# A change to a kernel

A Trainium2 kernel in Tile for eight cores. Each change is traced through the code before it is run; then its result is given, and at the end why.

## The inputs

From the reference program:

~~~python
kernel_name = 'mk_seq_postln_d1_jaxref_r8_66d5f3'
~~~

The reference program's inputs, by name, type and shape, before any split over the cores:

~~~text
L0_attn_x: bfloat16 [2, 2048, 128]
L0_attn_ln_gamma: bfloat16 [128]
L0_attn_ln_beta: bfloat16 [128]
L0_attn_in_proj_w: bfloat16 [512, 128]
L0_attn_conv_w: bfloat16 [256, 1, 4]
L0_attn_conv_b: bfloat16 [256]
L0_attn_x_proj_w: bfloat16 [96, 256]
L0_attn_dt_proj_w: bfloat16 [256, 64]
L0_attn_dt_proj_b: bfloat16 [256]
L0_attn_A_log: bfloat16 [256, 16]
L0_attn_D: bfloat16 [256]
L0_attn_out_proj_w: bfloat16 [128, 256]
L0_ffn_Wg: bfloat16 [128, 8]
L0_ffn_bg: bfloat16 [8]
L0_ffn_W1: bfloat16 [8, 128, 512]
L0_ffn_b1: bfloat16 [8, 512]
L0_ffn_W2: bfloat16 [8, 512, 128]
L0_ffn_b2: bfloat16 [8, 128]
~~~

## The kernel

This version passes the check below.

~~~python
import numpy as np
import ml_dtypes
import concourse.bass as bass
import concourse.tile as tile
from concourse import mybir
F32 = mybir.dt.float32
BF = mybir.dt.bfloat16
HF = mybir.dt.float16
ACTF = mybir.ActivationFunctionType
ALU = mybir.AluOpType
ALL8 = [list(range(8))]
def input_shard_spec():
    return {"L0_attn_x": ("core_a", None, None)}
def _tables():
    un = np.zeros((128, 4, 2, 128))
    red = np.zeros((128, 4, 2, 128))
    for b in range(2):
        for c in range(4):
            for h in range(2):
                for a in range(16):
                    for nh in range(2):
                        src = b * 64 + c * 16 + a
                        dst = nh * 64 + b * 32 + h * 16 + a
                        un[src, c, h, dst] = 1
                        red[dst, c, h, src] = 1
    first = np.zeros((128, 512))
    sb = np.zeros((128, 2), np.float32)
    first[:, 0:128] = np.eye(128)
    first[:, 128:256] = 2 * np.eye(128)
    first[:, 256:320] = np.vstack([np.eye(64), np.eye(64)])
    first[:, 384:512] = np.eye(128)
    first[127, 384:512] -= 1
    sb[:127, 0] = 1
    sb[127, 1] = 1
    bf = ml_dtypes.bfloat16
    return first.astype(bf), sb, un.reshape(128, 1024).astype(bf), red.reshape(128, 1024).astype(bf)
def kernel(tc, ins, outs):
    nc = tc.nc
    I = {k.replace("L0_attn_", "").replace("L0_ffn_", "f_"): v for k, v in ins.items()}
    I = {k: v[tuple(slice(None) for _ in v.shape)] for k, v in I.items()}
    out = outs[0][:, :, :]
    first_np, sb_np, un_np, red_np = _tables()
    t_sb = nc.inline_tensor(sb_np, name="t_sb")
    t_first = nc.inline_tensor(first_np, name="t_first")
    t_un = nc.inline_tensor(un_np, name="t_un")
    t_red = nc.inline_tensor(red_np, name="t_red")
    t_mask = nc.inline_tensor(np.array([[0.0], [1.0], [1.0], [1.0]], np.float32), name="t_mask")
    pid = nc.sync.partition_id()
    c = pid % 4
    from contextlib import ExitStack
    with ExitStack() as st:
        W = st.enter_context(tc.tile_pool(name="w", bufs=1))
        S = st.enter_context(tc.tile_pool(name="s", bufs=1))
        R = st.enter_context(tc.tile_pool(name="r", bufs=2))
        D = st.enter_context(tc.tile_pool(name="dr", bufs=1, space=bass.MemoryType.DRAM))
        PA = st.enter_context(tc.tile_pool(name="pa", bufs=2, space=bass.MemoryType.PSUM))
        PB = st.enter_context(tc.tile_pool(name="pb", bufs=2, space=bass.MemoryType.PSUM))
        PC = st.enter_context(tc.tile_pool(name="pc", bufs=1, space=bass.MemoryType.PSUM))
        PD = st.enter_context(tc.tile_pool(name="pd", bufs=2, space=bass.MemoryType.PSUM))
        PE_ = st.enter_context(tc.tile_pool(name="pe", bufs=1, space=bass.MemoryType.PSUM))
        xt = S.tile([128, 4, 128], BF, name="xt")
        xh = S.tile([12, 128], BF, name="xh")
        tab = W.tile([128, 512], BF, name="tab")
        sbt = W.tile([128, 2], F32, name="sbt")
        w1p = W.tile([128, 8, 512], HF, name="w1p")
        pre = W.tile([128, 2], F32, name="pre")
        eps6 = W.tile([128, 1], F32, name="eps6")
        identb, id2, redA, shift = tab[:, 0:128], tab[:, 128:256], tab[:, 256:384], tab[:, 384:512]
        win = W.tile([128, 2, 2, 128], BF, name="win")
        cw = W.tile([128, 2, 4], BF, name="cw")
        vec = W.tile([128, 8], BF, name="vec")
        xpw = W.tile([96, 256], BF, name="xpw")
        dtw = W.tile([128, 2, 64], BF, name="dtw")
        opw = W.tile([128, 256], BF, name="opw")
        alog = W.tile([128, 8], BF, name="alog")
        unw = W.tile([128, 8, 128], BF, name="unw")
        redw = W.tile([128, 8, 128], BF, name="redw")
        maskt = W.tile([128, 1], F32, name="maskt")
        w1 = W.tile([128, 8, 512], BF, name="w1")
        w2 = W.tile([128, 8, 4, 128], BF, name="w2")
        b2 = W.tile([128, 8, 128], BF, name="b2")
        wg = W.tile([128, 8], BF, name="wg")
        bgt = W.tile([1, 8], BF, name="bgt")
        bgf = W.tile([1, 8], F32, name="bgf")
        wgf = W.tile([128, 8], F32, name="wgf")
        warm = W.tile([128, 512], BF, name="warm")
        identh = W.tile([128, 128], HF, name="identh")
        identf = W.tile([128, 128], F32, name="identf")
        xperm = W.tile([96, 96], BF, name="xperm")
        vecf = W.tile([128, 8], F32, name="vecf")
        ones_b = W.tile([128, 128], BF, name="ones_b")
        ones_f = W.tile([1, 128], F32, name="ones_f")
        nhalf = W.tile([128, 8], F32, name="nhalf")
        none8 = W.tile([128, 8], F32, name="none8")
        dg = W.tile([128, 8, 128], BF, name="dg")
        wz = W.tile([128, 2, 128], HF, name="wz")
        xpt = W.tile([128, 2, 96], BF, name="xpt")
        dtt = W.tile([64, 2, 128], BF, name="dtt")
        owt = W.tile([128, 2, 128], BF, name="owt")
        A = W.tile([128, 8], F32, name="A")
        st6 = S.tile([128, 5, 6], F32, name="st6")
        mv = S.tile([128, 5, 2], F32, name="mv")
        rstd = S.tile([128, 5], F32, name="rstd")
        hT = S.tile([128, 4, 131], HF, name="hT")
        uc = S.tile([128, 2, 4, 128], HF, name="uc")
        sz = S.tile([128, 2, 4, 128], BF, name="sz")
        xd = S.tile([96, 512], HF, name="xd")
        dd = S.tile([128, 4, 2, 2, 128], BF, name="dd")
        uD = S.tile([128, 2, 4, 128], BF, name="uD")
        NA = 3
        ab = [S.tile([128, 8, 514], F32, name=f"ab{i}") for i in range(NA)]
        dbb = [S.tile([128, 8, 514], BF, name=f"dbb{i}") for i in range(2)]
        hsb = [S.tile([128, 8, 514], BF, name=f"hsb{i}") for i in range(2)]
        bcb = [S.tile([128, 2, 8, 512], HF, name=f"bcb{i}") for i in range(2)]
        zt = ab[2][:, 0:2, 2:514]
        xn = bcb[1][:, 0, 0:2, :].rearrange("p j t -> p (j t)")[:, 0:640].rearrange("p (k t) -> p k t", k=5)
        wconv = bcb[1][:, 1, 0:2, :].rearrange("p h (k d) -> p h k d", k=4)
        rc = [S.tile([128, 2, 2, 128], BF, name=f"rc{k}") for k in range(4)]
        bcd = [D.tile([32, 8, 128], HF, name=f"bcd{k}") for k in range(4)]
        yr = [S.tile([128, 256], BF, name=f"yr{k}") for k in range(4)]
        ev = [S.tile([128, 8, 128], BF, name=f"ev{k}") for k in range(4)]
        x1 = S.tile([128, 4, 128], F32, name="x1")
        x1T = S.tile([128, 4, 128], HF, name="x1T")
        acc = S.tile([128, 4, 128], F32, name="acc")
        wgt = S.tile([128, 4, 8], F32, name="wgt")
        fo = S.tile([128, 4, 128], BF, name="fo")
        shared = [t[:] for t in rc + bcd + yr + ev]
        EN = mybir.EngineType
        with tc.collective(replica_groups=ALL8, shared_outs=shared, sems=16) as cc, tc.manual_schedule(
            engines={EN.Pool, EN.DVE, EN.Activation, EN.PE, EN.SP}
        ):
            sm = cc.sems
            x = I["x"]
            ap = bass.AP
            nc.scalar.dma_start(out=cw[:], in_=I["conv_w"].rearrange("(h p) o k -> p h (o k)", p=128))
            nc.scalar.dma_start(out=tab[:], in_=t_first[:, :])
            nc.scalar.dma_start(out=win[:].rearrange("p q h m -> p (q h) m"), in_=I["in_proj_w"].rearrange("(g p) m -> p g m", p=128))
            v0 = x[0, bass.ds(c * 128, 128), :]
            nc.sync.dma_start(
                out=xt[:], in_=ap(v0.tensor, v0.offset, [[128, 128], [512 * 128, 4], [1, 128]], runtime_checks=v0.runtime_checks)
            )
            vh = x[0, bass.ds(c * 128 + 509, 3), :]
            nc.sync.dma_start(
                out=xh[3:12, :], in_=ap(vh.tensor, vh.offset, [[512 * 128, 3], [128, 3], [1, 128]], runtime_checks=vh.runtime_checks)
            )
            nc.sync.dma_start(out=xh[0:3, :], in_=x[0, bass.ds((c * 128 + 2045) % 2048, 3), :])
            nc.scalar.dma_start(out=xpw[:], in_=I["x_proj_w"][:, :])
            nc.scalar.dma_start(out=dtw[:], in_=I["dt_proj_w"].rearrange("(h p) m -> p h m", p=128))
            for i, nm in enumerate(["ln_gamma", "ln_beta"]):
                nc.gpsimd.dma_start(out=vec[:, i : i + 1], in_=I[nm].unsqueeze(1))
            for i, nm in enumerate(["conv_b", "dt_proj_b", "D"]):
                nc.gpsimd.dma_start(out=vec[:, 2 + 2 * i : 4 + 2 * i], in_=I[nm].rearrange("(h p) -> p h", p=128))
            nc.sync.dma_start(out=maskt[:], in_=t_mask[bass.ds(c, 1), :].to_broadcast([128, 1]))
            nc.sync.dma_start(out=unw[:].rearrange("p a b -> p (a b)"), in_=t_un[:, :])
            for nh in range(2):
                for b in range(2):
                    va = I["A_log"][bass.ds(pid * 16, 16), nh * 8 : nh * 8 + 8]
                    nc.sync.dma_start(
                        out=alog[nh * 64 + b * 32 : nh * 64 + b * 32 + 32, :],
                        in_=ap(va.tensor, va.offset, [[128 * 16, 2], [16, 16], [1, 8]], runtime_checks=va.runtime_checks),
                    )
            nc.scalar.dma_start(out=opw[:], in_=I["out_proj_w"][:, :])
            w2v = I["f_W2"].rearrange("e (q h) d -> h e q d", h=128)
            nc.sync.dma_start(out=w1[:], in_=I["f_W1"].rearrange("e d h -> d e h"))
            nc.sync.dma_start(out=w2[:, 0:4], in_=w2v[:, 0:4])
            nc.sync.dma_start(out=redw[:].rearrange("p a b -> p (a b)"), in_=t_red[:, :])
            nc.vector.memset(warm[:], 0.0)
            scr = [PD.tile([128, 512], F32, name="pd")]
            def keep(n):
                for _ in range(n):
                    nc.tensor.matmul(scr[0][:], warm[:, 0:128], warm[:], start=True, stop=True)
            keep(10)
            nc.gpsimd.memset(nhalf[:], -0.5)
            nc.gpsimd.memset(eps6[:], 1e-6)
            nc.gpsimd.memset(none8[:], -1.0)
            nc.scalar.activation(pre[:, 0:1], warm[:, 0:1], ACTF.Sqrt)
            nc.gpsimd.tensor_copy(vecf[:], vec[:])
            nc.vector.tensor_copy(identh[:], identb)
            nc.vector.tensor_copy(xperm[:, 0:64], identb[0:96, 0:64])
            nc.vector.tensor_copy(
                xperm[:, 64:96].rearrange("p (n q j) -> p n q j", n=2, q=2),
                identb[0:96, 64:96].rearrange("p (q n j) -> p n q j", n=2, q=2),
            )
            nc.vector.memset(mv[:, 4, :], 1.0)
            nc.vector.tensor_tensor(
                out=dg[:],
                in0=identb.unsqueeze(1).to_broadcast([128, 8, 128]),
                in1=cw[:].rearrange("p h k -> p (h k)").unsqueeze(2).to_broadcast([128, 8, 128]),
                op=ALU.mult,
            )
            for h in range(2):
                ps = PA.tile([128, 4, 128], F32, name="ps")
                nc.tensor.matmul(ps[:], win[:, 0, h, :], dg[:, 4 * h : 4 * h + 4, :], start=True, stop=True)
                nc.scalar.copy(wconv[:, h], ps[:])
            pw_ = PC.tile([128, 4, 128], F32, name="py")
            for h in range(2):
                nc.tensor.matmul(pw_[:, h, :], win[:, 1, h, :], identb, start=True, stop=True)
            for k in range(4):
                nc.vector.bn_stats(st6[:, k, :], xt[:, k, :])
            nc.vector.bn_stats(st6[0:12, 4, :], xh[:])
            for k in range(4):
                nc.vector.bn_aggr(mv[:, k, :], st6[:, k, :])
            nc.vector.bn_aggr(mv[0:12, 4, :], st6[0:12, 4, :])
            nc.scalar.activation(rstd[:], mv[:, :, 1], ACTF.Sqrt, bias=eps6[:, 0:1])
            nc.vector.reciprocal(rstd[:], rstd[:])
            pe1 = PE_.tile([128, 4, 128], F32, name="pe")
            for h in range(2):
                nc.tensor.matmul(pe1[:, h, 0:96], xpw[:, h * 128 : h * 128 + 128], xperm[0:96, 0:96], start=True, stop=True)
                nc.tensor.matmul(pe1[0:64, 2 + h, :], dtw[:, h, :], identb, start=True, stop=True)
            nc.scalar.copy(xpt[:], pe1[:, 0:2, 0:96])
            nc.scalar.copy(dtt[:], pe1[0:64, 2:4, :])
            nc.scalar.activation(pre[:, 1:2], warm[:, 0:1], ACTF.Silu)
            keep(7)
            for k in range(4):
                nc.vector.tensor_scalar(xn[:, k, :], xt[:, k, :], mv[:, k, 0:1], rstd[:, k : k + 1], ALU.subtract, ALU.mult)
            nc.vector.tensor_scalar(xn[0:12, 4, :], xh[:], mv[0:12, 4, 0:1], rstd[0:12, 4:5], ALU.subtract, ALU.mult)
            ps = PD.tile([128, 4, 128], F32, name="pd")
            for k in range(4):
                nc.tensor.matmul(ps[:, k, :], xn[:, k, :], identh[:], start=True, stop=True)
            ps2 = PE_.tile([128, 512], F32, name="pe")
            nc.tensor.matmul(ps2[:, 0:12], xn[0:12, 4, :], identh[0:12, 0:12], start=True, stop=True)
            keep(4)
            nc.vector.tensor_scalar(hT[:, 0:2, 3:131], ps[:, 0:2], vecf[:, 0:1], vecf[:, 1:2], ALU.mult, ALU.add)
            nc.scalar.activation(hT[:, 2:4, 3:131], ps[:, 2:4], ACTF.Identity, bias=vecf[:, 1:2], scale=vecf[:, 0:1])
            nc.vector.tensor_scalar(
                hT[:, :, 0:3], ps2[:, 0:12].rearrange("p (k t) -> p k t", k=4), vecf[:, 0:1], vecf[:, 1:2], ALU.mult, ALU.add
            )
            nc.vector.tensor_scalar_mul(hT[:, 0, 0:3], hT[:, 0, 0:3], maskt[:, 0:1])
            nc.vector.tensor_copy(wz[:], pw_[:, 0:2, :])
            for h in range(2):
                ps = PA.tile([128, 4, 128], F32, name="ps")
                for kk in range(4):
                    nc.tensor.matmul(ps[:], wconv[:, h, kk, :], hT[:, :, kk : kk + 128], start=(kk == 0), stop=(kk == 3))
                nc.scalar.activation(uc[:, h], ps[:], ACTF.Silu, bias=vecf[:, 2 + h : 3 + h])
            pz = [PC.tile([128, 512], F32, name="py"), PE_.tile([128, 512], F32, name="pe")]
            for h in range(2):
                nc.tensor.matmul(pz[h][:], wz[:, h, :], hT[:, :, 3:131], start=True, stop=True)
            px = PD.tile([128, 512], F32, name="pd")
            for h in range(2):
                nc.tensor.matmul(px[0:96, :], xpt[:, h, :], uc[:, h], start=(h == 0), stop=(h == 1))
            nc.vector.tensor_copy(xd[0:64, :], px[0:64, :])
            nc.vector.tensor_copy(xd[64:96, :], px[64:96, :])
            n0 = n1 = 0
            for k in range(4):
                n0 = cc.remote_dma_broadcast_einops(bcd[k][:], xd[64:96, k * 128 : k * 128 + 128], remote_sem=sm[k], repeat="R n t -> S n R t")
            for h in range(2):
                ps = PA.tile([128, 4, 128], F32, name="ps")
                nc.tensor.matmul(ps[:], dtt[:, h, :], xd[0:64, :], start=True, stop=True)
                nc.scalar.activation(dd[:, :, 0, h, :], ps[:], ACTF.Softplus, bias=vecf[:, 4 + h : 5 + h])
            for h in range(2):
                nc.vector.tensor_tensor(out=dd[:, :, 1, h, :], in0=dd[:, :, 0, h, :], in1=uc[:, h], op=ALU.mult)
            for k in range(4):
                n1 = cc.remote_dma_broadcast_einops(
                    rc[k][:].rearrange("p a b d -> p (a b d)"),
                    dd[:, k].rearrange("p a b d -> p (a b d)"),
                    remote_sem=sm[4 + k],
                    rearrange="R (S a) f -> S (R a) f",
                    sizes={"a": 16},
                )
            for k in range(4):
                cc.wait_inc(sm[k], n0, acquire=[bcd[k][:]])
                cc.wait_inc(sm[4 + k], n1, acquire=[rc[k][:]])
            keep(8)
            for t in ab:
                nc.gpsimd.memset(t[:, :, 0:2], 0.0)
            for t in dbb:
                nc.gpsimd.memset(t[:, :, 0:2], 0.0)
            nc.gpsimd.memset(ones_b[:], 1.0)
            nc.gpsimd.memset(ones_f[:], 1.0)
            nc.gpsimd.memset(b2[:], 0.0)
            nc.scalar.activation(A[:], alog[:], ACTF.Exp)
            nc.vector.tensor_scalar_mul(A[:], A[:], -1.0)
            for h in range(2):
                nc.scalar.activation(zt[:, h], pz[h][:], ACTF.Tanh, scale=0.5)
            for h in range(2):
                nc.vector.tensor_scalar_mul(uD[:, h], uc[:, h], vecf[:, 6 + h : 7 + h])
            for h in range(2):
                nc.vector.scalar_tensor_tensor(
                    sz[:, h].rearrange("p k t -> p (k t)"), zt[:, h], 1.0, pz[h][:], ALU.add, ALU.mult
                )
            po_ = PD.tile([128, 4, 128], F32, name="pd")
            for h in range(2):
                nc.tensor.matmul(po_[:, h, :], opw[:, h * 128 : h * 128 + 128], identb, start=True, stop=True)
            nc.vector.tensor_scalar_mul(owt[:], po_[:, 0:2, :], 0.5)
            nc.vector.tensor_copy(identf[:], identb)
            def load_moe():
                nc.sync.dma_start(out=b2[0:1], in_=I["f_b2"].unsqueeze(0))
                nc.sync.dma_start(out=sbt[:], in_=t_sb[:, :])
                nc.sync.dma_start(out=wg[:], in_=I["f_Wg"][:, :])
                nc.sync.dma_start(out=bgt[:], in_=I["f_bg"].unsqueeze(0))
            def shift_w1(e):
                p = PA.tile([128, 512], F32, name="ps")
                nc.tensor.matmul(p[:], shift, w1[:, e, :], start=True, stop=True)
                nc.scalar.copy(w1p[0:127, e, :], p[0:127])
            def load_bc(k, q, lo=0, hi=8):
                bc = bcb[k % 2]
                for nh in range(2):
                    for b in range(2):
                        p0 = nh * 64 + b * 32
                        src = bcd[k][q * 8 + nh * 16 + lo : q * 8 + nh * 16 + hi, 4 * b : 4 * b + 4, :]
                        src = src.rearrange("n c t -> n (c t)").unsqueeze(0).to_broadcast([32, hi - lo, 512])
                        nc.sync.dma_start(out=bc[p0 : p0 + 32, q, lo:hi], in_=src)
            pdl = {}
            dut = {}
            pdu = {}
            def unperm_u(k):
                pdu[k] = PA.tile([128, 512], F32, name="ps")
                unperm_(k, 1, pdu[k])
                dut[k] = R.tile([128, 512], BF, name="du", bufs=4)
                nc.scalar.copy(dut[k][:], pdu[k][:])
            def unperm_d(k):
                pdl[k] = PB.tile([128, 512], F32, name="pb")
                unperm_(k, 0, pdl[k])
            def unperm_(k, q, pp):
                for c4 in range(4):
                    for h in range(2):
                        nc.tensor.matmul(
                            pp[:, c4 * 128 : c4 * 128 + 128], unw[:, c4 * 2 + h, :], rc[k][:, q, h, :], start=(h == 0), stop=(h == 1)
                        )
            def exp_(n):
                k, j = divmod(n, 8)
                nc.scalar.activation(ab[k % NA][:, j, 2:514], pdl[k][:], ACTF.Exp, scale=A[:, j : j + 1])
            def db(p, eng):
                k, q = divmod(p, 4)
                eng.tensor_tensor(
                    out=dbb[k % 2][:, 2 * q : 2 * q + 2, 2:514],
                    in0=dut[k][:].unsqueeze(1).to_broadcast([128, 2, 512]),
                    in1=bcb[k % 2][:, 0, 2 * q : 2 * q + 2],
                    op=ALU.mult,
                )
            def col(p):
                k, q = divmod(p, 4)
                if k:
                    nc.vector.tensor_copy(dbb[k % 2][:, 2 * q : 2 * q + 2, 1:2], hsb[(k - 1) % 2][:, 2 * q : 2 * q + 2, 513:514])
            def scan(n):
                k, j = divmod(n, 8)
                nc.vector.tensor_tensor_scan(hsb[k % 2][:, j], ab[k % NA][:, j], dbb[k % 2][:, j], 0.0, ALU.mult, ALU.add)
            def hc2(n):
                k, j = divmod(n, 8)
                nc.vector.tensor_tensor(
                    out=dbb[k % 2][:, j : j + 2, 2:514], in0=hsb[k % 2][:, j : j + 2, 2:514], in1=bcb[k % 2][:, 1, j : j + 2], op=ALU.mult
                )
            def hcs(ms):
                ms = list(ms)
                while ms:
                    if len(ms) > 1 and ms[1] == ms[0] + 1:
                        hc2(ms[0])
                        ms = ms[2:]
                    else:
                        hc(ms.pop(0), nc.vector)
            def hc(n, eng):
                k, j = divmod(n, 8)
                eng.tensor_tensor(out=dbb[k % 2][:, j, 2:514], in0=hsb[k % 2][:, j, 2:514], in1=bcb[k % 2][:, 1, j], op=ALU.mult)
            py = {}
            cnt = {}
            def red(n):
                k, j = divmod(n, 8)
                i = cnt.get(k, 0)
                cnt[k] = i + 1
                if n >= 29:
                    for h in range(2):
                        for c4 in range(4):
                            nc.tensor.matmul(
                                py[k][:, h * 128 : h * 128 + 128],
                                redw[:, c4 * 2 + h, :],
                                dbb[k % 2][:, j, 2 + c4 * 128 : 2 + c4 * 128 + 128],
                                start=False,
                                stop=(n == 31 and c4 == 3 and h == 1),
                                skip_group_check=True,
                            )
                    if n == 31:
                        ycopy(k, py[k])
                    return
                last = 7 if k < 3 else 4
                if i == 0:
                    py[k] = PC.tile([128, 512], F32, name="py")
                p = py[k]
                nc.tensor.matmul(p[:], redA, dbb[k % 2][:, j, 2:514], start=(i == 0), stop=(i == last))
                if i == last:
                    ya = R.tile([128, 512], BF, name="ya")
                    nc.scalar.copy(ya[:], p[:])
                    py[k] = ya
            def ycopy(k, p):
                ys = R.tile([128, 256], BF, name="ys")
                nc.scalar.copy(ys[:], p[:, 0:256])
                py[k] = ys
            def red2(k):
                p = PA.tile([128, 512], F32, name="ps") if k < 3 else PC.tile([128, 512], F32, name="py")
                for h in range(2):
                    for c4 in range(4):
                        nc.tensor.matmul(
                            p[:, h * 128 : h * 128 + 128],
                            redw[:, c4 * 2 + h, :],
                            py[k][:, c4 * 128 : c4 * 128 + 128],
                            start=(c4 == 0 and h == 0),
                            stop=(k < 3 and c4 == 3 and h == 1),
                            skip_group_check=True,
                        )
                if k == 3:
                    py[k] = p
                    return
                ycopy(k, p)
            def ysend(k):
                n = cc.remote_dma_broadcast_einops(yr[k][:], py[k][:], remote_sem=sm[8 + k], rearrange="R (S a) f -> S (R a) f", sizes={"a": 16})
                cc.wait_inc(sm[8 + k], n, acquire=[yr[k][:]])
            s3 = {}
            def s3a(k):
                yg = R.tile([128, 2, 128], BF, name="yg")
                nc.vector.tensor_tensor(out=yg[:], in0=yr[k][:].rearrange("p (h t) -> p h t", h=2), in1=sz[:, :, k, :], op=ALU.mult)
                s3[k] = (s3[k], yg)
            def s3a_pre(k):
                po = PE_.tile([128, 512], F32, name="pe")
                po = po[:, 0:128]
                nc.tensor.matmul(po, id2, xt[:, k, :], start=True, stop=False)
                for h in range(2):
                    nc.tensor.matmul(po, uD[:, h, k, :], owt[:, h, :], start=False, stop=False)
                s3[k] = po
            def s3a_pe(k):
                po, yg = s3[k]
                for h in range(2):
                    nc.tensor.matmul(po, yg[:, h, :], owt[:, h, :], start=False, stop=(h == 1))
                s3[k] = po
            def ln_stats(src):
                s6 = R.tile([128, 6], F32, name="s6")
                m2 = R.tile([128, 2], F32, name="m2")
                nc.vector.bn_stats(s6[:], src)
                nc.vector.bn_aggr(m2[:], s6[:])
                rs = R.tile([128, 1], F32, name="rs")
                nc.vector.tensor_scalar_add(rs[:], m2[:, 1:2], 1e-5)
                nc.gpsimd.tensor_tensor(out=rs[:], in0=rs[:], in1=nhalf[:, 0:1], op=ALU.pow)
                return m2, rs
            def s3b(k):
                s3[k] = (s3[k],) + ln_stats(s3[k])
            def s3c(k):
                po, m2, rs = s3[k]
                nc.vector.tensor_scalar(x1[:, k, :], po, m2[:, 0:1], rs[:, 0:1], ALU.subtract, ALU.mult)
            def s3c_pe(k):
                pt = PE_.tile([128, 512], F32, name="pe")[:, 0:128]
                nc.tensor.transpose(pt, x1[:, k, :], identf[:])
                x1Tf = R.tile([128, 128], F32, name="x1Tf")
                nc.scalar.activation(x1T[:, k, :], pt, ACTF.Identity, bias=sbt[:, 1:2], scale=sbt[:, 0:1])
                nc.scalar.copy(x1Tf[:], pt)
                s3[k] = x1Tf
            def s3c_lg(k):
                x1Tf = s3[k]
                pg = PE_.tile([128, 512], F32, name="pe")
                nc.tensor.matmul(pg[:, 0:8], x1Tf[:], wgf[:], start=True, stop=False)
                nc.tensor.matmul(pg[:, 0:8], ones_f[:], bgf[:], start=False, stop=True)
                s3[k] = pg
            def s3d(k):
                pg = s3[k]
                m8 = R.tile([128, 8], F32, name="m8")
                nc.vector.max(m8[:], pg[:, 0:8])
                nm = R.tile([128, 1], F32, name="nm")
                nc.vector.tensor_scalar_mul(nm[:], m8[:, 0:1], -0.5)
                th = R.tile([128, 8], F32, name="th")
                nc.scalar.activation(th[:], pg[:, 0:8], ACTF.Tanh, bias=nm[:, 0:1], scale=0.5)
                lg = R.tile([128, 8], F32, name="lg")
                nc.scalar.copy(lg[:], pg[:, 0:8])
                pg = lg
                s3[k] = (pg, m8, th)
            def s3e(k):
                pg, m8, th = s3[k]
                if k < 2:
                    t1 = R.tile([128, 8], F32, name="t1")
                    t2 = R.tile([128, 8], F32, name="t2")
                    t3 = R.tile([128, 1], F32, name="t3")
                    P = nc.gpsimd
                    P.tensor_scalar(t1[:], th[:], -1.0, 1.0, ALU.mult, ALU.add)
                    P.tensor_tensor(out=t1[:], in0=t1[:], in1=none8[:], op=ALU.pow)
                    P.tensor_scalar_add(t2[:], th[:], 1.0)
                    P.tensor_tensor(out=t2[:], in0=t2[:], in1=t1[:], op=ALU.mult)
                    P.tensor_tensor(out=t1[:, 0:4], in0=t2[:, 0:4], in1=t2[:, 4:8], op=ALU.add)
                    P.tensor_tensor(out=t1[:, 4:6], in0=t1[:, 0:2], in1=t1[:, 2:4], op=ALU.add)
                    P.tensor_tensor(out=t3[:], in0=t1[:, 4:5], in1=t1[:, 5:6], op=ALU.add)
                    P.tensor_tensor(out=t3[:], in0=t3[:], in1=none8[:, 0:1], op=ALU.pow)
                    P.tensor_scalar(t1[:], pg[:, 0:8], m8[:, 1:2], t3[:, 0:1], ALU.is_ge, ALU.mult)
                    P.tensor_tensor(out=wgt[:, k, :], in0=t1[:], in1=t2[:], op=ALU.mult)
                    return
                dn = R.tile([128, 8], F32, name="dn")
                nc.vector.tensor_scalar(dn[:], th[:], -1.0, 1.0, ALU.mult, ALU.add)
                nc.vector.reciprocal(dn[:], dn[:])
                ex = R.tile([128, 8], F32, name="ex")
                su = R.tile([128, 1], F32, name="su")
                nc.vector.scalar_tensor_tensor(ex[:], th[:], 1.0, dn[:], ALU.add, ALU.mult, accum_out=su[:])
                nc.vector.reciprocal(su[:], su[:])
                nc.vector.scalar_tensor_tensor(ex[:], pg[:, 0:8], m8[:, 1:2], ex[:], ALU.is_ge, ALU.mult)
                nc.vector.tensor_scalar_mul(wgt[:, k, :], ex[:], su[:, 0:1])
            gts = {}
            pos = {}
            def moe1(k, e):
                ph = PA.tile([128, 4, 128], F32, name="ps")
                for q in range(4):
                    nc.tensor.matmul(ph[:, q, :], w1p[:, e, q * 128 : q * 128 + 128], x1T[:, k, :], start=True, stop=True)
                g = R.tile([128, 4, 128], BF, name="g", bufs=6)
                nc.scalar.activation(g[:], ph[:], ACTF.Gelu)
                gts[k, e] = g
            banks = []
            accp = []
            scaled = {}
            used = [0]
            owner = {}
            def moe2(k, e):
                if not banks:
                    banks.extend([PD.tile([128, 512], F32, name="pd"), PD.tile([128, 512], F32, name="pd"), PB.tile([128, 512], F32, name="pb")])
                    accp.append(PB.tile([128, 512], F32, name="pb"))
                i = used[0] % len(banks)
                if owner.get(i) in pos:
                    moe_dve(*owner[i])
                owner[i] = (k, e)
                po = banks[i][:, 0:128]
                used[0] += 1
                nc.tensor.matmul(po, ones_b[:], b2[:, e, :], start=True, stop=False)
                for q in range(4):
                    nc.tensor.matmul(po, gts[k, e][:, q, :], w2[:, e, q, :], start=False, stop=(q == 3))
                pos[k, e] = po
            def moe_pe(k, e):
                if e < 8:
                    moe1(k, e)
                if e >= 1:
                    moe2(k, e - 1)
            def moe_dve(k, e):
                if (k, e) not in pos:
                    return
                if k < 2:
                    sc = R.tile([128, 128], HF, name="sc", bufs=4)
                    nc.scalar.activation(sc[:], pos.pop((k, e)), ACTF.Identity, scale=wgt[:, k, e : e + 1])
                    scaled[k, e] = sc
                    return
                nc.vector.scalar_tensor_tensor(
                    acc[:, k, :], pos.pop((k, e)), wgt[:, k, e : e + 1], x1[:, k, :] if e == 0 else acc[:, k, :], ALU.mult, ALU.add
                )
            def moe_acc(k, e):
                o = accp[0][:, k * 128 : k * 128 + 128]
                nc.tensor.matmul(o, identh[:], scaled[k, e][:], start=(e == 0), stop=False, skip_group_check=True)
                if e == 7:
                    nc.tensor.matmul(o, identf[:], x1[:, k, :], start=False, stop=True, skip_group_check=True)
            def facc(k):
                return accp[0][:, k * 128 : k * 128 + 128] if k < 2 else acc[:, k, :]
            def fin_a(k):
                s3[k] = ln_stats(facc(k))
            ov = out.rearrange("b (k c p) d -> b k p c d", k=4, c=4, p=128)
            def fin_b(k):
                m2, rs = s3[k]
                nc.vector.tensor_scalar(fo[:, k, :], facc(k), m2[:, 0:1], rs[:, 0:1], ALU.subtract, ALU.mult)
            def fin_c(k):
                n = cc.remote_dma_broadcast_einops(ev[k][:], fo[:, k, :], remote_sem=sm[12 + k], repeat="R p f -> S p R f")
                cc.wait_inc(sm[12 + k], n, acquire=[ev[k][:]])
                for b in range(2):
                    nc.sync.dma_start(out=ov[b, k], in_=ev[k][:, 4 * b : 4 * b + 4, :])
            load_bc(0, 0, 0, 4)
            load_bc(0, 0, 4, 8)
            load_bc(0, 1)
            load_bc(1, 0)
            load_bc(1, 1)
            unperm_u(0)
            unperm_d(0)
            db(0, nc.vector)
            for n in range(8):
                exp_(n)
                if n == 3:
                    unperm_u(1)
                    unperm_d(1)
            for n in range(8, 16):
                exp_(n)
                if n == 9:
                    unperm_u(2)
                    unperm_d(2)
            for n in range(16, 24):
                exp_(n)
                if n == 17:
                    unperm_u(3)
            load_moe()
            nc.gpsimd.dma_start(out=w1p[127:128], in_=I["f_b1"].unsqueeze(0))
            for p in range(1, 4):
                db(p, nc.gpsimd)
            nc.gpsimd.tensor_tensor(out=uD[:], in0=uD[:], in1=sz[:], op=ALU.mult)
            load_bc(2, 0)
            nc.sync.dma_start(out=w2[:, 4:8], in_=w2v[:, 4:8])
            slots = {}
            pslots = {}
            mslots = {}
            def put(n, f, *a):
                slots.setdefault(n, []).append((f, a))
            def putp(n, f, *a):
                pslots.setdefault(n, []).append((f, a))
            for k in range(3):
                putp((13, 20, 28)[k], s3a_pre, k)
            for k, tt in ((0, (13, 14, 15, 17, 18, 18, 19, 20)), (1, (20, 21, 22, 24, 25, 25, 26, 27)), (2, (28, 29, 29, 30, 31, 99, 99, 99))):
                for f, p_, n in zip((s3a, s3a_pe, s3b, s3c, s3c_pe, s3c_lg, s3d, s3e), (0, 1, 0, 0, 1, 1, 0, 0), tt):
                    (putp if p_ else put)(n, f, k)
            mcount = {19: 1, 20: 1, 21: 2, 22: 1, 23: 2, 24: 1, 25: 1, 26: 1, 27: 1, 28: 2, 29: 2, 30: 2}
            todo = [(k, e) for k in range(2) for e in range(9)]
            aslots = {}
            cslots = {}
            for n in sorted(mcount):
                for _ in range(mcount[n]):
                    k, e = todo.pop(0)
                    mslots.setdefault(n, []).append((k, e))
                    if e >= 1:
                        at = max(n + 1, 21 + 7 * k)
                        aslots.setdefault(at, []).append((k, e - 1))
                        cslots.setdefault(at + 1, []).append((k, e - 1))
            rest = todo
            on_pool = {8, 12, 16, 20, 24, 25, 26, 27, 28, 30}
            pool_q = []
            dve_q = []
            red_q = []
            for n in range(32):
                k, j = divmod(n, 8)
                if n % 2 == 0 and n // 2 + 4 < 16:
                    db(n // 2 + 4, nc.gpsimd)
                for m in [m for m in pool_q if m <= n - 1]:
                    hc(m, nc.gpsimd)
                    pool_q.remove(m)
                if n == 10:
                    unperm_d(3)
                if n % 2 and (n + 1) // 2 < 16:
                    col((n + 1) // 2)
                scan(n)
                (pool_q if n in on_pool else dve_q).append(n)
                red_q.append(n)
                if j == 7:
                    hcs(dve_q)
                    dve_q = []
                for f, a_ in pslots.get(n, ()):
                    f(*a_)
                for m in [m for m in red_q if m not in dve_q and m <= n - 3 - (m in on_pool) or (j == 0 and m < n) or (n == 30 and m < 29)]:
                    red(m)
                    red_q.remove(m)
                if j == 1 and k >= 1:
                    red2(k - 1)
                if n == 31:
                    moe1(2, 0)
                    moe1(2, 1)
                    red2(3)
                    red(29)
                    red_q = [30, 31]
                if 10 <= n < 18:
                    exp_(n + 14)
                    shift_w1(n - 10)
                if n == 16:
                    nc.scalar.copy(bgf[:], bgt[:])
                    nc.scalar.copy(wgf[:], wg[:])
                if n < 15:
                    keep(2)
                elif n == 15:
                    scr[0] = PB.tile([128, 512], F32, name="pb")
                for k_, e in cslots.get(n, ()):
                    moe_acc(k_, e)
                for k_, e in aslots.get(n, ()):
                    moe_dve(k_, e)
                for k_, e in mslots.get(n, ()):
                    moe_pe(k_, e)
                for f, a_ in slots.get(n, ()):
                    f(*a_)
                if 15 <= n < 19:
                    keep(1)
                lag = 2 if n < 6 else 1
                ms = [m for m in dve_q if m <= n - lag]
                if ms and (len(ms) > 1 or ms[0] + 1 in on_pool or ms[0] <= n - 3 or n >= 29):
                    hcs(ms)
                    dve_q = [m for m in dve_q if m not in ms]
                if j == 2 and k >= 1:
                    ysend(k - 1)
                if n == 10:
                    load_bc(2, 1)
                    load_bc(3, 0)
                if j == 7 and k == 1:
                    load_bc(3, 1)
            for m in red_q:
                red(m)
            ysend(3)
            s3c_lg(2)
            moe2(2, 0)
            for k, e in cslots.get(32, ()):
                moe_acc(k, e)
            for k, e in rest:
                moe_pe(k, e)
            s3d(2)
            moe_pe(2, 2)
            s3a_pre(3)
            fin_a(0)
            for k, e in rest:
                moe_dve(k, e - 1)
            for k, e in rest:
                moe_acc(k, e - 1)
            s3e(2)
            moe_pe(2, 3)
            moe_dve(2, 0)
            s3a(3)
            s3a_pe(3)
            moe_pe(2, 4)
            fin_b(0)
            fin_c(0)
            s3b(3)
            moe_dve(2, 1)
            moe_dve(2, 2)
            moe_pe(2, 5)
            s3c(3)
            moe_pe(2, 6)
            s3c_pe(3)
            moe_dve(2, 3)
            moe_pe(2, 7)
            fin_a(1)
            moe_dve(2, 4)
            s3c_lg(3)
            moe_dve(2, 5)
            s3d(3)
            fin_b(1)
            fin_c(1)
            moe_pe(2, 8)
            moe_dve(2, 6)
            s3e(3)
            banks.append(PC.tile([128, 512], F32, name="py"))
            moe_pe(3, 0)
            moe_dve(2, 7)
            moe_pe(3, 1)
            fin_a(2)
            moe_pe(3, 2)
            moe_dve(3, 0)
            moe_pe(3, 3)
            moe_dve(3, 1)
            fin_b(2)
            fin_c(2)
            moe_pe(3, 4)
            moe_dve(3, 2)
            for e in range(5, 9):
                moe_pe(3, e)
                moe_dve(3, e - 2)
            moe_dve(3, 7)
            fin_a(3)
            fin_b(3)
            fin_c(3)
~~~

## The check

Each version is built for the chip and then run in the instruction-level simulator with its race detector on. The run must end, and the outputs must be finite and agree with the reference within bounds. A version can fail by a data race, a semaphore race, a deadlock, NaN or inf, wrong values, a read of memory that it has not written, or a refusal by the build. The simulator fills memory that was never written with NaN and refuses most reads of bytes that still belong to an earlier tile. Tile gives a tile its slot at its first write; tiles of one tag take their slots in the order in which the code first writes them, while other ready work may be reordered; a deadlock over slots is found when the kernel is built.

## Change 1, to the kernel above

~~~diff
--- before.py
+++ after.py
@@ -91,7 +91,6 @@
         ones_b = W.tile([128, 128], BF, name="ones_b")
         ones_f = W.tile([1, 128], F32, name="ones_f")
         nhalf = W.tile([128, 8], F32, name="nhalf")
-        none8 = W.tile([128, 8], F32, name="none8")
         dg = W.tile([128, 8, 128], BF, name="dg")
         wz = W.tile([128, 2, 128], HF, name="wz")
         xpt = W.tile([128, 2, 96], BF, name="xpt")
@@ -172,7 +171,6 @@
             keep(10)
             nc.gpsimd.memset(nhalf[:], -0.5)
             nc.gpsimd.memset(eps6[:], 1e-6)
-            nc.gpsimd.memset(none8[:], -1.0)
             nc.scalar.activation(pre[:, 0:1], warm[:, 0:1], ACTF.Sqrt)
             nc.gpsimd.tensor_copy(vecf[:], vec[:])
             nc.vector.tensor_copy(identh[:], identb)
@@ -461,31 +459,27 @@
                 s3[k] = (pg, m8, th)
             def s3e(k):
                 pg, m8, th = s3[k]
-                if k < 2:
-                    t1 = R.tile([128, 8], F32, name="t1")
-                    t2 = R.tile([128, 8], F32, name="t2")
-                    t3 = R.tile([128, 1], F32, name="t3")
-                    P = nc.gpsimd
-                    P.tensor_scalar(t1[:], th[:], -1.0, 1.0, ALU.mult, ALU.add)
-                    P.tensor_tensor(out=t1[:], in0=t1[:], in1=none8[:], op=ALU.pow)
-                    P.tensor_scalar_add(t2[:], th[:], 1.0)
-                    P.tensor_tensor(out=t2[:], in0=t2[:], in1=t1[:], op=ALU.mult)
-                    P.tensor_tensor(out=t1[:, 0:4], in0=t2[:, 0:4], in1=t2[:, 4:8], op=ALU.add)
-                    P.tensor_tensor(out=t1[:, 4:6], in0=t1[:, 0:2], in1=t1[:, 2:4], op=ALU.add)
-                    P.tensor_tensor(out=t3[:], in0=t1[:, 4:5], in1=t1[:, 5:6], op=ALU.add)
-                    P.tensor_tensor(out=t3[:], in0=t3[:], in1=none8[:, 0:1], op=ALU.pow)
-                    P.tensor_scalar(t1[:], pg[:, 0:8], m8[:, 1:2], t3[:, 0:1], ALU.is_ge, ALU.mult)
-                    P.tensor_tensor(out=wgt[:, k, :], in0=t1[:], in1=t2[:], op=ALU.mult)
-                    return
                 dn = R.tile([128, 8], F32, name="dn")
-                nc.vector.tensor_scalar(dn[:], th[:], -1.0, 1.0, ALU.mult, ALU.add)
-                nc.vector.reciprocal(dn[:], dn[:])
+                V = nc.vector
+                ops = [
+                    lambda: V.tensor_scalar(dn[:], th[:], -1.0, 1.0, ALU.mult, ALU.add),
+                    lambda: V.reciprocal(dn[:], dn[:]),
+                    lambda: V.scalar_tensor_tensor(ex[:], th[:], 1.0, dn[:], ALU.add, ALU.mult, accum_out=su[:]),
+                    lambda: V.reciprocal(su[:], su[:]),
+                    lambda: V.scalar_tensor_tensor(ex[:], pg[:, 0:8], m8[:, 1:2], ex[:], ALU.is_ge, ALU.mult),
+                    lambda: V.tensor_scalar_mul(wgt[:, k, :], ex[:], su[:, 0:1]),
+                ]
                 ex = R.tile([128, 8], F32, name="ex")
                 su = R.tile([128, 1], F32, name="su")
-                nc.vector.scalar_tensor_tensor(ex[:], th[:], 1.0, dn[:], ALU.add, ALU.mult, accum_out=su[:])
-                nc.vector.reciprocal(su[:], su[:])
-                nc.vector.scalar_tensor_tensor(ex[:], pg[:, 0:8], m8[:, 1:2], ex[:], ALU.is_ge, ALU.mult)
-                nc.vector.tensor_scalar_mul(wgt[:, k, :], ex[:], su[:, 0:1])
+                if k < 2:
+                    drips.extend(ops)
+                else:
+                    for f in ops:
+                        f()
+            drips = []
+            def drip():
+                if drips:
+                    drips.pop(0)()
             gts = {}
             pos = {}
             def moe1(k, e):
@@ -589,7 +583,7 @@
             for k, tt in ((0, (13, 14, 15, 17, 18, 18, 19, 20)), (1, (20, 21, 22, 24, 25, 25, 26, 27)), (2, (28, 29, 29, 30, 31, 99, 99, 99))):
                 for f, p_, n in zip((s3a, s3a_pe, s3b, s3c, s3c_pe, s3c_lg, s3d, s3e), (0, 1, 0, 0, 1, 1, 0, 0), tt):
                     (putp if p_ else put)(n, f, k)
-            mcount = {19: 1, 20: 1, 21: 2, 22: 1, 23: 2, 24: 1, 25: 1, 26: 1, 27: 1, 28: 2, 29: 2, 30: 2}
+            mcount = {21: 1, 22: 1, 23: 2, 24: 1, 25: 2, 26: 1, 27: 1, 28: 1, 29: 1, 30: 2}
             todo = [(k, e) for k in range(2) for e in range(9)]
             aslots = {}
             cslots = {}
@@ -598,11 +592,11 @@
                     k, e = todo.pop(0)
                     mslots.setdefault(n, []).append((k, e))
                     if e >= 1:
-                        at = max(n + 1, 21 + 7 * k)
+                        at = max(n + 1, 24 + 7 * k)
                         aslots.setdefault(at, []).append((k, e - 1))
                         cslots.setdefault(at + 1, []).append((k, e - 1))
             rest = todo
-            on_pool = {8, 12, 16, 20, 24, 25, 26, 27, 28, 30}
+            on_pool = {8, 16, 20, 24, 25, 26, 27, 28, 30}
             pool_q = []
             dve_q = []
             red_q = []
@@ -618,21 +612,21 @@
                 if n % 2 and (n + 1) // 2 < 16:
                     col((n + 1) // 2)
                 scan(n)
+                drip()
                 (pool_q if n in on_pool else dve_q).append(n)
                 red_q.append(n)
                 if j == 7:
                     hcs(dve_q)
                     dve_q = []
                 for f, a_ in pslots.get(n, ()):
-                    f(*a_)
+                    if n < 31:
+                        f(*a_)
                 for m in [m for m in red_q if m not in dve_q and m <= n - 3 - (m in on_pool) or (j == 0 and m < n) or (n == 30 and m < 29)]:
                     red(m)
                     red_q.remove(m)
                 if j == 1 and k >= 1:
                     red2(k - 1)
                 if n == 31:
-                    moe1(2, 0)
-                    moe1(2, 1)
                     red2(3)
                     red(29)
                     red_q = [30, 31]
@@ -661,6 +655,7 @@
                 if ms and (len(ms) > 1 or ms[0] + 1 in on_pool or ms[0] <= n - 3 or n >= 29):
                     hcs(ms)
                     dve_q = [m for m in dve_q if m not in ms]
+                drip()
                 if j == 2 and k >= 1:
                     ysend(k - 1)
                 if n == 10:
@@ -668,51 +663,58 @@
                     load_bc(3, 0)
                 if j == 7 and k == 1:
                     load_bc(3, 1)
+            s3c_pe(2)
             for m in red_q:
                 red(m)
             ysend(3)
+            banks.append(PC.tile([128, 512], F32, name="py"))
+            moe1(2, 0)
             s3c_lg(2)
-            moe2(2, 0)
+            moe1(2, 1)
+            s3d(2)
+            s3a_pre(3)
             for k, e in cslots.get(32, ()):
                 moe_acc(k, e)
+            for k, e in aslots.get(32, ()):
+                moe_dve(k, e)
+            moe2(2, 0)
+            fin_a(0)
             for k, e in rest:
                 moe_pe(k, e)
-            s3d(2)
+                if (k, e - 1) in pos:
+                    moe_dve(k, e - 1)
+            s3e(2)
             moe_pe(2, 2)
-            s3a_pre(3)
-            fin_a(0)
-            for k, e in rest:
-                moe_dve(k, e - 1)
-            for k, e in rest:
-                moe_acc(k, e - 1)
-            s3e(2)
-            moe_pe(2, 3)
             moe_dve(2, 0)
             s3a(3)
             s3a_pe(3)
-            moe_pe(2, 4)
+            moe_pe(2, 3)
             fin_b(0)
             fin_c(0)
             s3b(3)
+            for k, e in cslots.get(33, ()):
+                moe_acc(k, e)
+            for k, e in rest:
+                moe_acc(k, e - 1)
             moe_dve(2, 1)
+            moe_pe(2, 4)
             moe_dve(2, 2)
+            s3c(3)
             moe_pe(2, 5)
-            s3c(3)
+            s3c_pe(3)
+            fin_a(1)
+            moe_dve(2, 3)
             moe_pe(2, 6)
-            s3c_pe(3)
-            moe_dve(2, 3)
-            moe_pe(2, 7)
-            fin_a(1)
             moe_dve(2, 4)
             s3c_lg(3)
-            moe_dve(2, 5)
-            s3d(3)
             fin_b(1)
             fin_c(1)
+            s3d(3)
+            moe_pe(2, 7)
+            moe_dve(2, 5)
+            s3e(3)
             moe_pe(2, 8)
             moe_dve(2, 6)
-            s3e(3)
-            banks.append(PC.tile([128, 512], F32, name="py"))
             moe_pe(3, 0)
             moe_dve(2, 7)
             moe_pe(3, 1)
~~~

### Trace

1. The diff, in order.
- `none8` and its memset are removed.
- `s3e` now builds six VectorE lambdas. For k < 2 they go into `drips`, and `drip()` issues one per call.
- `mcount` shrinks and starts at 21. The floor of `at` becomes 24 + 7k.
- 12 leaves `on_pool`.
- Two `drip()` calls are added per trip. `pslots` are skipped at n = 31.
- `moe1(2, 0)` and `moe1(2, 1)` leave the n = 31 block.
- The tail is rewritten. `s3c_pe(2)` runs after the loop, and `banks.append(PC.tile(...))` moves up before `moe2(2, 0)`. The `rest` loop now issues `moe_dve` inside it, and the `moe_acc` calls for `rest` come later. Tags touched include `py`, `pe`, `ps`, `g`, `sc`.

2. Does any reader of `none8` remain? Its readers were `P.tensor_tensor(out=t1[:], in0=t1[:], in1=none8[:], op=ALU.pow)` and the `t3` line, both in the removed block. None is left. `ex` and `su` are bound after the lambdas are built but before any lambda is called, and each `s3e` call has its own closure. This closes.

3. Is `wgt[:, 0]` ready in time? `s3e(0)` runs in the slots of n = 20. The drips issue op 1 at the end of 20, ops 2 and 3 at 21, ops 4 and 5 at 22, and op 6 after the scan of 23. The first `moe_dve` of k = 0 is at 24. For k = 1 the ops run from 27 to 30, and the first `moe_dve` is at 31. Both are written before they are read.

4. The `mcount` trips by hand, sum 13. n = 21 takes (0,0), 22 takes (0,1), 23 takes (0,2) and (0,3), 24 takes (0,4), 25 takes (0,5) and (0,6), 26 takes (0,7), 27 takes (0,8), 28 takes (1,0), 29 takes (1,1), 30 takes (1,2) and (1,3).
So `moe2` is called for (0,0) to (0,7), then (1,0), (1,1), (1,2), and `used[0]` is 11 at the loop's end. `rest` holds (1,4) to (1,8), five entries, where the earlier `mcount` summed to 17 and left one.
At n = 24 the three banks hold (0,0), (0,1), (0,2), and `moe_dve` empties them before `moe2(0,3)`. At n = 31 (1,0), (1,1), (1,2) are emptied. No early eviction occurs in the loop.

5. Tag `pe`, one slot: is there an overlap? `s3a_pre(2)` at 28, `s3c(2)` reads it at 30, then after the loop `s3c_pe(2)`, `s3c_lg(2)`, `s3d(2)` and `s3a_pre(3)`. Each tile's last reader is issued before the next first write. At n = 31 only `s3c_pe(2)` was skipped, and it is issued after the loop. Tag `py`: `ycopy(3)` is issued by `red(31)` before the new bank is first written. Both close.

6. Removing 12 from `on_pool` sends scan 12 to `dve_q`. `hcs` emits it on VectorE, and `red` counts by `cnt`, so all eight contributions of k = 1 still arrive. This closes.

7. Tag `sc`: `R.tile([128, 128], HF, name="sc", bufs=4)`, written by ScalarE in `moe_dve` for k < 2 and released by the PE matmul in `moe_acc`. In the loop n = 24 writes three and n = 25 first issues their three `moe_acc` before the next write, so four suffice. n = 31 writes (1,0), (1,1), (1,2), and the `cslots.get(32)` loop accumulates them before `rest`. `aslots` at 32 and `cslots` at 33 are empty.

8. Does the `rest` loop fit four slots? It calls `moe_dve(k, e - 1)` for (1,3), (1,4), (1,5), (1,6), (1,7): five `sc` tiles. The four slots are full after (1,6). The write of `sc` (1,7) therefore needs `moe_acc(1, 3)` to finish on PE. That matmul is issued only after `s3b(3)`, in `for k, e in rest: moe_acc(k, e - 1)`.

9. Can PE get there? Between the loop and that line PE has `moe_pe(2, 2)`, `s3a_pe(3)` and `moe_pe(2, 3)`. The last includes `moe2(2, 2)`, which reads `gts[2, 2]`. That tile is the Gelu of `moe1(2, 2)`, issued on ScalarE after the write of `sc` (1,7).
The kernel runs under `tc.manual_schedule` with PE and Activation named, which reads as keeping the written order there. The Trainium skill's PSUM page states ScalarE's queue is strict FIFO, and its TensorE page states MATMULs stay in program order.
So ScalarE waits at `sc` (1,7) for `moe_acc(1, 3)`. PE stands before that at `moe2(2, 2)`, waiting for the Gelu queued behind `sc` (1,7). This is a cycle with no exit.

10. A second place: the bank index with four banks. `moe2(2, 0)` takes 11 % 4 = 3. Then (1,3), (1,4), (1,5) take 0, 1, 2, and (1,6) takes 15 % 4 = 3, whose owner (2,0) is still in `pos`. This calls `moe_dve(2, 0)`, which reads `wgt[:, 2, 0:1]`. The only writer of that column is `s3e(2)`, issued after the `rest` loop. The read is of unwritten bytes, in execution only.

11. Tag `g`, six slots: (1,3), (2,0), (2,1) are live on entering `rest`, and each trip adds one and frees one. This closes.

12. Weighing: two faults. The `sc` cycle is a deadlock over slots, which is found when the kernel is built, ahead of any simulated read. The unwritten `wgt` column would be met only if the build let the order through, for example by moving `moe_acc(1, 3)` forward. The forecast is a deadlock over the fifth `sc` tile.

Verdict before the run: it deadlocks (chance of passing: 3 in 100).

### Result

The version deadlocked.

~~~text
concourse.bass_interp.DeadlockException: Deadlock detected!
Tile sc_1179 (needed by I-1180, InstActivation from kernel.py::521) is waiting for a slot of tag 'sc' (without tag= or offset=, a tile's tag is its name) of pool 'r' (bufs=4); all of that tag's slots are held by sc_1129, sc_1143, sc_1157, sc_1172.
If the tiles on a line above must be live at the same time, raise bufs= for their tag or give some of them another tag.
Core 0, ins I-1196, InstActivation from kernel.py::490 deadlocked waiting for instruction I-1180, InstActivation from kernel.py::521 to start in instruction I-1196
Core 0, ins I-1212, InstActivation from kernel.py::490 deadlocked waiting for instruction I-1196, InstActivation from kernel.py::490 to start in instruction I-1212
Core 0, ins I-1214, InstMatmult from kernel.py::509 deadlocked waiting for instruction I-1196, InstActivation from kernel.py::490 to complete in instruction I-1214
Core 0, ins I-1215, InstMatmult from kernel.py::509 deadlocked waiting for instruction I-1196, InstActivation from kernel.py::490 to complete in instruction I-1215
Core 0, ins I-1215, InstMatmult from kernel.py::509 deadlocked waiting for instruction I-1214, InstMatmult from kernel.py::509 to start in instruction I-1215
Core 0, ins I-1216, InstMatmult from kernel.py::509 deadlocked waiting for instruction I-1215, InstMatmult from kernel.py::509 to start in instruction I-1216
Core 0, ins I-1230, InstMatmult from kernel.py::529 deadlocked waiting for instruction I-121
~~~

## Trying a fix

Steps 8 and 9 found it: sc_1179 is the fifth `sc` tile, and its writer I-1180 (line 521) holds Gelu I-1196 (490), for which matmul I-1214 (509) waits. The printout is cut. Five slots keep the order; step 10 also needs `s3e(2)` before `rest`.

~~~diff
--- before.py
+++ after.py
@@ -518,5 +518,5 @@
                     return
                 if k < 2:
-                    sc = R.tile([128, 128], HF, name="sc", bufs=4)
+                    sc = R.tile([128, 128], HF, name="sc", bufs=5)
                     nc.scalar.activation(sc[:], pos.pop((k, e)), ACTF.Identity, scale=wgt[:, k, e : e + 1])
                     scaled[k, e] = sc
@@ -680,9 +680,9 @@
             moe2(2, 0)
             fin_a(0)
+            s3e(2)
             for k, e in rest:
                 moe_pe(k, e)
                 if (k, e - 1) in pos:
                     moe_dve(k, e - 1)
-            s3e(2)
             moe_pe(2, 2)
             moe_dve(2, 0)
~~~

The three `sc` tiles of the loop's end are accumulated before `rest`, so (1,3) to (1,7) get all five slots. Bank 3's eviction of (2,0) then follows the writes of `wgt[:, 2, :]`. The fifth slot costs 256 bytes per partition; the printed tiles add up to about 208,000 bytes of roughly 212,992. Later bank evictions find emptied owners, and `g` stays within six. A space refusal or an overlooked slot is the remaining risk, and it looks small. Chance of passing: 91 in 100.

The patched version passed the check.

The patched version passed: five `sc` slots and `s3e(2)` before `rest` together clear the build and the simulated run; it was not run on a chip. The patch cures the fault and keeps the late `moe_acc` calls. It gives up 256 bytes per partition and the place of `s3e(2)` behind `rest`. No run tested either part alone. Freeing `sc` tiles by a `moe_acc` inside the `rest` loop would need no extra slot.

## Why change 1 failed

The deciding rule, stated by the message, is that a tile waits until a slot of its tag is free; with each engine kept in written order, the freeing read must not stand behind work that follows the blocked write. In the original kernel `rest` held only (1,8), hence one `sc` tile.

Step 10's fault was cured unseen. Its rule is that an eviction runs `moe_dve` early, so the weights it reads must be written before it.

On a chip. The build stops while the instructions are being ordered, so no program exists and nothing reaches a chip.

The trace in hindsight. The verdict was right, and steps 8 and 9 decided it. Step 9's "reads as keeping the written order" was a guess, and the message bears it out.

Step 11 is false in "(1,3), (2,0), (2,1) are live on entering `rest`": `moe2(2, 0)` is issued before that loop, so (1,3) and (2,1) are live. "each trip adds one" is also false, since (1,8) adds none. Its conclusion stands.

Step 10's second fault recounts correctly, but no run showed it.

To carry over. When a change leaves more loop trips to a tail, count the tiles of each tag written there before the first freeing read, and check whether that read stands on its engine behind work that depends on the blocked write.
